# A change to a kernel

A Trainium2 kernel in raw Bass for eight cores. Each change is traced through the code before it is run; then its result is given, and at the end why.

## The inputs

From the reference program:

~~~python
kernel_name = 'mk_seq_postln_d1_jaxref_4096_a620c1'
def setup_inputs(seed: int = 0):
    np.random.seed(seed)
    _w = jnp.asarray
    def _L0_attn_setup():
        import jax, jax.numpy as jnp
        import numpy as np
        from jax import lax
        BLOCK_LEN = 128
        NEG_INF = -1000000000.0
        key = jax.random.key(seed)
        ks = jax.random.split(key, 8)
        N, L, Dm = (2, 8192, 4096)
        W, H, dh = (1024, 16, 64)
        s = lambda fan: 1.0 / np.sqrt(fan)
        return {'inputs': jax.random.normal(ks[0], (N, L, Dm), jnp.float32), 'conv_w': jax.random.normal(ks[1], (3, Dm, 3 * W), jnp.float32) * s(3 * Dm), 'conv_b': jnp.zeros((3 * W,), jnp.float32), 'wq': jax.random.normal(ks[2], (W, H, dh), jnp.float32) * s(W), 'bq': jnp.zeros((H, dh), jnp.float32), 'wk': jax.random.normal(ks[3], (W, H, dh), jnp.float32) * s(W), 'bk': jnp.zeros((H, dh), jnp.float32), 'wv': jax.random.normal(ks[4], (W, H, dh), jnp.float32) * s(W), 'bv': jnp.zeros((H, dh), jnp.float32), 'wo': jax.random.normal(ks[5], (H, dh, W), jnp.float32) * s(H * dh), 'bo': jnp.zeros((W,), jnp.float32), 'proj_w': jax.random.normal(ks[6], (W, Dm), jnp.float32) * s(W), 'proj_b': jnp.zeros((Dm,), jnp.float32)}
    _L0_attn_in = _L0_attn_setup()
    def _L0_ffn_setup():
        import jax, jax.numpy as jnp
        import numpy as np
        B, L, H, Dh, M = (4, 2048, 16, 256, 1024)
        D = H * Dh
        key = jax.random.key(seed)
        kx, ku, kd, kp = jax.random.split(key, 4)
        x = jax.random.normal(kx, (B, L, D), dtype=jnp.float32)
        up = jax.random.normal(ku, (H, Dh, M), dtype=jnp.float32)
        down = jax.random.normal(kd, (H, M, Dh), dtype=jnp.float32)
        perm = jax.random.permutation(kp, D)
        return {'x': x, 'up': up, 'down': down, 'perm': perm}
    _L0_ffn_in = _L0_ffn_setup()
    _d = {
        "L0_attn_inputs": _L0_attn_in["inputs"],
        "L0_attn_conv_w": _L0_attn_in["conv_w"],
        "L0_attn_conv_b": _L0_attn_in["conv_b"],
        "L0_attn_wq": _L0_attn_in["wq"],
        "L0_attn_bq": _L0_attn_in["bq"],
        "L0_attn_wk": _L0_attn_in["wk"],
        "L0_attn_bk": _L0_attn_in["bk"],
        "L0_attn_wv": _L0_attn_in["wv"],
        "L0_attn_bv": _L0_attn_in["bv"],
        "L0_attn_wo": _L0_attn_in["wo"],
        "L0_attn_bo": _L0_attn_in["bo"],
        "L0_attn_proj_w": _L0_attn_in["proj_w"],
        "L0_attn_proj_b": _L0_attn_in["proj_b"],
        "L0_ffn_up": _L0_ffn_in["up"],
        "L0_ffn_down": _L0_ffn_in["down"],
        "L0_ffn_perm": _L0_ffn_in["perm"],
    }
    _x0 = _d["L0_attn_inputs"]
    _d["L0_attn_inputs"] = jax.random.normal(jax.random.fold_in(jax.random.key(seed), 1), (1, 8192, 4096), dtype=_x0.dtype)
    del _x0
    return _d
~~~

## The kernel

This version passes the check below. Lines that stand in the diff are not repeated here, as marked.

~~~python
import numpy as np
import ml_dtypes
import concourse.bass as bass
import concourse.mybir as mybir
from contextlib import ExitStack
from concourse.bass_utils import run_bass_kernel_spmd
F32 = mybir.dt.float32
BF16 = mybir.dt.bfloat16
I32 = mybir.dt.int32
AF = mybir.ActivationFunctionType
ALU = mybir.AluOpType
AX = mybir.AxisListType
NCORE = 8
T = 1024
D = 4096
W = 1024
H = 16
CO = 3072
NB = 8
NG = 8
GROUPS = ([(c, g) for g in range(NG) for c in (0, 1)]
          + [(c, g) for c in range(2, 23) for g in range(NG)]
          + [(23, g) for g in (4, 5, 6, 7, 1, 2, 3, 0)])
LAST = {c: max(i for i, cg in enumerate(GROUPS) if cg[0] == c) for c in range(24)}
TAIL = len(GROUPS) - NG
EVAC0 = {LAST[c] + 2: c for c in range(23)}
EVAC1 = {LAST[c] + (3 if c else 2): c for c in range(23)}
SEMS = ['cset', 'ck', 'xst0', 'xst1', 'xst2', 'xst3', 'xst4',
        'wst0', 'wst1', 'wst2', 'wld',
        'dve_v', 'dve_t', 'dve_u', 'act_u', 'pe_u', 'act_a', 'dve_ev',
        'dve_const', 'dve_khz',
        'pe_qkv', 'act_qkv',
# ... lines 33 to 50 stand in the diff
    if hf and h < RELOAD:
        owner = H - 1 - (RELOAD - 1 - h)
        return WSLOT[owner % NW], (3 if owner >= NW else 2)
    return WSLOT[h % NW], (2 if h >= NW else 1)
def bf(t, o32, *shape):
    n = int(np.prod(shape))
    ap = t[:, o32:o32 + n // 2].bitcast(BF16)
    return fold(ap, shape)
def f32(t, o32, *shape):
    n = int(np.prod(shape))
    return fold(t[:, o32:o32 + n], shape)
def fold(ap, shape):
    if len(shape) == 1:
        return ap
    names = [f"d{i}" for i in range(len(shape))]
    return ap.rearrange("p (" + " ".join(names) + ") -> p " + " ".join(names),
                        **{n: s for n, s in zip(names, shape)})
class Mem:
    def __init__(self, nc, ent):
        self.nc = nc
        self.dram(nc)
        sb = lambda n, s, d: ent(nc.sbuf_tensor(n, s, d))
        self.c_ident = sb("c_ident", [128, 128], BF16)
        self.c_mask = sb("c_mask", [128, 128], BF16)
        self.c_perm = sb("c_perm", [128, 32], I32)
        self.c_convb = sb("c_convb", [128, 24], F32)
        self.c_bq = sb("c_bq", [128, 8], F32)
        self.c_bqs = sb("c_bqs", [128, 8], F32)
        self.c_bk = sb("c_bk", [128, 8], F32)
        self.c_bv = sb("c_bv", [128, 8], F32)
# ... lines 81 to 87 stand in the diff
        AR = sb("AR", [128, 52256], F32)
        AR1 = AR[:, 0:16384]
        AR2 = AR[:, 16384:32768]
        AR3 = AR[:, 32768:45056]
        SC = AR[:, 45056:49152]
        SC2 = AR[:, 49152:50720]
        self.PS = ent(nc.psum_tensor("PS", [128, 8, 512], F32))
        self.V = bf(AR, 0, 32, 4, 512)
        self.xstage5 = f32(AR, 32768, 5, 2, 2, 513)
        self.wstage = f32(AR, 45056, 3, 3, 512)
        self.U = bf(AR, 49664, 2, 4, 4, 128)
        self.Uf = bf(AR, 49664, 2, 4, 512)
        self.tsum = f32(AR, 51712, 512)
        self.half = sb("half", [128, 512], F32)[:, :]
        self.qh = bf(AR1, 0, 8, 1024)
        self.khLz = f32(AR1, 4096, 4096)
        self.khHz = f32(AR1, 8192, 4096)
        self.khL = bf(AR1, 4096, 8, 1024)
        self.khH = bf(AR1, 8192, 8, 1024)
        self.vh = bf(AR1, 12288, 8, 1024)
        self.R = f32(AR, 0, NR, 2, 512)
        self.Wring = bf(AR, 24576, NW, 4096)
        self.Wup = bf(AR, 24576, NW, 2, 2, 1024)[:, :, 0, :, :]
# ... lines 111 to 123 stand in the diff
        self.pw = bf(AR2, 0, 4, 8, 1024)
        self.qkv = bf(AR3, 0, 24, 1024)
# ... lines 126 to 145 stand in the diff
        self.d_wk = ein("wk", [W, W], F32)
        self.d_wv = ein("wv", [W, W], F32)
        self.d_bq = ein("bq", [128, 8], F32)
        self.d_bk = ein("bk", [128, 8], F32)
# ... lines 150 to 170 stand in the diff
           + [('k', m, tt) for m in range(8) for tt in range(2)]
           + [('v', b, mh) for b in range(NB) for mh in range(2)])
def tensor_prog(t, M, S):
    for i, (c, g) in enumerate(GROUPS):
        t.wait_ge(S['act_u'], i + 1)
        t.wait_ge(S['dve_u'], i + 1)
        if c < 2:
            t.wait_ge(S['dve_v'], 2 * g + 2)
        elif i == 0 or GROUPS[i - 1][0] != c:
            t.wait_ge(S['dve_ev'], 2 * (c - 1))
        for k in range(4):
            for j, u in enumerate((0, 2, 3, 1)):
                mm = t.matmul(M.bank((c % 2) * 4 + j), M.U[:, i % 2, u, k, :],
                              M.V[:, g * 4 + k, j, :],
                              start=(i % 8 == 0 and k == 0) if c > 1 else (g == 0 and k == 0),
                              stop=(i == LAST[c] and k == 3))
        mm.then_inc(S['pe_u'], 1)
    for i, (kind, a, b) in enumerate(QKV_SEQ):
        if i == 0:
            t.wait_ge(S['wld'], 16)
            t.wait_ge(S['dve_ev'], 46)
        if i == 16:
            t.wait_ge(S['wld'], 32)
        if i == 32:
            t.wait_ge(S['wld'], 48)
            t.wait_ge(S['dve_ev'], 48)
        if i >= 2:
            t.wait_ge(S['act_qkv'], i - 1)
        for k in range(8):
            if kind == 'q':
                l, r = M.wq[:, k, a * 128:(a + 1) * 128], M.qkv[:, k, b * 512:(b + 1) * 512]
            elif kind == 'k':
                l, r = M.wk[:, k, a * 128:(a + 1) * 128], M.qkv[:, 8 + k, b * 512:(b + 1) * 512]
            else:
                l, r = M.qkv[:, 16 + k, a * 128:(a + 1) * 128], M.wv[:, k, b * 512:(b + 1) * 512]
            mm = t.matmul(M.bank(i % 2), l, r, start=(k == 0), stop=(k == 7))
        mm.then_inc(S['pe_qkv'], 1)
    def scores(it):
        b, hg, pr = it // 2, it % 2, it % 2
        sc8 = M.scores(pr).rearrange("p (j n) -> p j n", j=8)
        if it >= 2:
            t.wait_ge(S['act_exp'], it - 1)
        for hl in range(8):
            h = hg * 8 + hl
            kh = M.khH if h % 2 else M.khL
            t.matmul(sc8[:, hl, :], M.qh[:, h // 2, b * 128:(b + 1) * 128],
                     kh[:, h // 2, b * 128:(b + 1) * 128],
                     start=(hl % 4 == 0), stop=False)
        for hl in range(8):
            mm = t.matmul(sc8[:, hl, :], M.c_ident[:, :], M.c_mask[:, :],
                          start=False, stop=(hl % 4 == 3))
# ... lines 222 to 232 stand in the diff
        for hl in range(8):
            mm = t.transpose(M.ptbank[pr][:, hl * 128:(hl + 1) * 128],
# ... lines 235 to 243 stand in the diff
            mm = t.matmul(ob[off:off + 64, hl // 2, :],
                          M.vh[:, b, h * 64:(h + 1) * 64], M.pT4[:, pr, hl, :],
# ... lines 246 to 251 stand in the diff
        for kc in range(8):
            mm = t.matmul(M.PS[:, 1, mo:mo + 1], M.wo[:, kc, mo * 128:(mo + 1) * 128],
                          M.c_bvb[:, kc:kc + 1], start=(kc == 0), stop=(kc == 7))
    mm.then_inc(S['pe_bvwo'], 1)
    for i in range(16):
        m, tt = i // 2, i % 2
        if i == 0:
            t.wait_ge(S['dve_bvwo'], 1)
        if i >= 2:
            t.wait_ge(S['act_wo'], i - 1)
        for c in range(8):
            mm = t.matmul(M.bank(i % 2), M.wo[:, c, m * 128:(m + 1) * 128],
                          M.o[:, c, tt * 512:(tt + 1) * 512],
                          start=(c == 0), stop=(c == 7))
        mm.then_inc(S['pe_wo'], 1)
    def fin_mean(k, bank):
        t.wait_ge(S['act_fq'], k + 1)
        t.matmul(M.bank(bank), M.c_onesf[0:64, :], M.half[0:64, :],
                 start=True, stop=True).then_inc(S['pe_fm'], 1)
    def fin_sq(k, bank):
        if bank == 7:
            t.wait_ge(S['dve_f'], 4 * k + 1)
        t.matmul(M.bank(bank), M.c_onesf[64:128, :], M.half[64:128, :],
                 start=True, stop=True).then_inc(S['pe_fe'], 1)
    def colsums(s, q, first, last):
        for j in range(2):
            t.matmul(M.PS[0:64, 6, :], M.c_ones[:, :], s[:, j, :],
                     start=(first and j == 0), stop=(last and j == 1))
        for j in range(2):
            mm = t.matmul(M.PS[64:128, 6, :], M.c_ones[:, :], q[:, j, :],
                          start=(first and j == 0), stop=(last and j == 1),
                          tile_position=(0, 64))
        return mm
    def stats(p):
        t.wait_ge(S['act_sq'], p + 1)
        if p == 16:
            t.wait_ge(S['act_fq'], 1)
# ... lines 289 to 299 stand in the diff
            mm = t.matmul(M.bank(i % 4), M.pw[:, n // 8, k, (n % 8) * 128:(n % 8 + 1) * 128],
                          M.ao[:, k, hf * 512:(hf + 1) * 512],
                          start=(k == 0), stop=(k == 7))
        mm.then_inc(S['pe_pj'], 1)
        if i % 2 and i >= 5:
            stats((i - 5) // 2)
        if i == 39:
            fin_mean(0, 4)
            fin_sq(0, 5)
    def up(n):
        slot, load = wslot(n)
        t.wait_ge(S[f'wl{slot}'], 16 * load)
        t.wait_ge(S['dve_yp'], n + 1)
        if n == 0:
            t.wait_ge(S['dve_s1'], 64)
        for mp in range(4):
            turn = 4 * n + mp
            if turn >= 2:
                t.wait_ge(S['act_g'], turn - 1)
            for m in range(2):
                col = (2 * mp + m) * 128
                for kc in range(2):
                    mm = t.matmul(M.bank(2 * (turn % 2) + m),
                                  M.Wup[:, slot, kc, col:col + 128], M.yp[:, n % 4, kc, :],
                                  start=(kc == 0), stop=(kc == 1))
            mm.then_inc(S['pe_up'], 1)
    def down(n):
        slot, _ = wslot(n)
        t.wait_ge(S['act_g'], 4 * n + 4)
        if n == 0:
            t.wait_ge(S['dve_f'], 3)
        else:
            t.wait_ge(S['dve_s2'], n)
        for dh in range(2):
            for mc in range(8):
                mm = t.matmul(M.bank(4 + dh), M.Wdn[:, slot, mc, dh * 128:(dh + 1) * 128],
                              M.hid[:, n % 2, mc, :], start=(mc == 0), stop=(mc == 7))
        mm.then_inc(S['pe_dn'], 1)
    def stats2(n):
        t.wait_ge(S['act_c'], n + 1)
        if n % 16 == 0:
            t.wait_ge(S['act_fq'], 2 + n // 16)
        colsums(M.sstat[:, 0, :, :], M.sstat[:, 1, :, :],
                n % 16 == 0, n % 16 == 15).then_inc(S['pe_s2'], 1)
    up(0)
    stats(30)
    stats(31)
    for n in range(NT):
        if n + 1 < NT:
            up(n + 1)
        if n == 1:
            fin_sq(1, 7)
        if n == 17:
            fin_mean(2, 7)
        down(n)
        if n == 0:
            fin_mean(1, 7)
        if n == 17:
            fin_sq(2, 7)
        if n >= 1:
            stats2(n - 1)
    stats2(NT - 1)
    t.wait_ge(S['act_g'], 4 * NT)
# ... lines 363 to 369 stand in the diff
    wst = [S[f'wst{n}'] for n in range(3)]
    def inputs(xg):
        v.wait_ge(xst[xg % 5], 16 * (xg // 5 + 1))
        e, o = M.xstage5[:, xg % 5, :, 0, :], M.xstage5[:, xg % 5, :, 1, :]
        e0, e1, o0, o1 = e[:, :, 0:512], e[:, :, 1:513], o[:, :, 0:512], o[:, :, 1:513]
        out = M.V[:, 2 * xg:2 * xg + 2, :, :]
        v.tensor_sub(out[:, :, 0, :], e0, e1)
        v.tensor_add(out[:, :, 1, :], o0, e1)
        v.tensor_sub(out[:, :, 2, :], e1, o0)
        v.tensor_sub(out[:, :, 3, :], o1, o0).then_inc(S['dve_v'], 1)
    nt = 0
    gathered = M.qkv.rearrange("p c (b r n) -> p c b r n", b=8, r=2)
    def half_out(c, sign, r, last_u):
        nonlocal nt
        ps = [M.bank((c % 2) * 4 + j) for j in range(4)]
        v.wait_ge(S['act_a'], c + 1)
        v.wait_ge(S['dve_u'], last_u)
        v.wait_ge(S['dve_ev'], 2 * c + r)
        v.scalar_tensor_tensor(M.tsum, ps[2], sign, M.half,
                               ALU.mult, ALU.add).then_inc(S['dve_t'], 1)
        nt += 1
        v.wait_ge(S['dve_t'], nt)
        v.tensor_add(gathered[:, c, :, r, :],
                     M.tsum.rearrange("p (b n) -> p b n", b=8),
                     ps[3 if r else 0].rearrange("p (b n) -> p b n", b=8)
                     ).then_inc(S['dve_ev'], 1)
    for i, (c, g) in enumerate(GROUPS):
        if c == 0:
            inputs(2 * g)
        if c == 1:
            inputs(2 * g + 1)
        w = M.wstage[:, i % 3, :, :]
        v.wait_ge(wst[i % 3], 16 * (i // 3 + 1))
        if i:
            v.wait_ge(S['dve_u'], i)
        n_out = sum(e < i for e in EVAC0) + sum(e < i for e in EVAC1)
        if n_out:
            v.wait_ge(S['dve_ev'], n_out)
        v.tensor_add(M.tsum, w[:, 0, :], w[:, 1, :]).then_inc(S['dve_t'], 1)
        nt += 1
        if i >= 2:
            v.wait_ge(S['pe_u'], i - 1)
        v.wait_ge(S['dve_t'], nt)
        v.tensor_add(M.Uf[:, i % 2, 2, :], M.tsum, w[:, 2, :])
        v.tensor_sub(M.Uf[:, i % 2, 3, :], M.tsum, w[:, 2, :]).then_inc(S['dve_u'], 1)
        if i in EVAC0:
            half_out(EVAC0[i], 0.5, 0, i + 1)
        if i in EVAC1:
            half_out(EVAC1[i], -0.5, 1, i + 1)
    v.wait_ge(S['pe_u'], TAIL + 5)
    v.memset(M.khLz[64:128, :], 0).then_inc(S['dve_khz'], 1)
    v.wait_ge(S['pe_u'], TAIL + 6)
    v.memset(M.khHz[0:64, :], 0).then_inc(S['dve_khz'], 1)
    half_out(23, 0.5, 0, len(GROUPS))
    half_out(23, -0.5, 1, len(GROUPS))
    def row_max(it):
        v.wait_ge(S['pe_sc'], it + 1)
        v.reduce_max(M.nmx[:, it % 2:it % 2 + 1], M.scores(it % 2), axis=AX.X,
                     negate=True).then_inc(S['dve_red'], 1)
    row_max(0)
    for it in range(16):
        pr = it % 2
        v.wait_ge(S['act_exp'], it + 1)
        if it:
            v.wait_ge(S['dve_p'], it)
        v.reduce_sum(M.ssum8, M.p[:, pr, :, :], axis=AX.X).then_inc(S['dve_soft'], 1)
        v.wait_ge(S['dve_soft'], 2 * it + 1)
        v.reciprocal(M.rec8, M.ssum8).then_inc(S['dve_soft'], 1)
        v.wait_ge(S['dve_soft'], 2 * it + 2)
        v.tensor_mul(M.p[:, pr, :, :], M.p[:, pr, :, :],
                     M.rec8.unsqueeze(2).broadcast_to([128, 8, 128])).then_inc(S['dve_p'], 1)
        if it < 15:
            row_max(it + 1)
        v.wait_ge(S['pe_tp'], it + 1)
        if it >= 2:
            v.wait_ge(S['pe_o'], it - 1)
        v.tensor_copy(M.pT2[:, pr, :].bitcast(I32),
                      M.ptbank[pr].bitcast(I32)).then_inc(S['dve_pt'], 1)
    v.wait_ge(S['pe_bvwo'], 1)
    v.scalar_tensor_tensor(M.c_bvwo[:, :], M.PS[:, 1, 0:8], 1.0, M.c_bo[:, :],
                           ALU.mult, ALU.add).then_inc(S['dve_bvwo'], 1)
    two = lambda ap: ap.unsqueeze(1).broadcast_to([128, 2, 512])
    def fin(k, bank_m, bank_e):
        mean, rstd = M.mean[:, k % 2, :], M.rstd[:, k % 2, :]
        v.wait_ge(S['pe_fm'], k + 1)
        v.tensor_copy(mean, M.bank(bank_m)).then_inc(S['dve_f'], 1)
        v.wait_ge(S['dve_f'], 4 * k + 1)
        v.tensor_mul(rstd, mean, mean).then_inc(S['dve_f'], 1)
        v.wait_ge(S['pe_fe'], k + 1)
        v.wait_ge(S['dve_f'], 4 * k + 2)
        v.tensor_sub(rstd, M.bank(bank_e), rstd).then_inc(S['dve_f'], 1)
    def fin_rstd(k):
        rstd = M.rstd[:, k % 2, :]
        v.wait_ge(S['act_sd'], k + 1)
        v.reciprocal(rstd, rstd).then_inc(S['dve_f'], 1)
# ... lines 465 to 471 stand in the diff
        v.tensor_mul(r, r, two(M.rstd[:, hf, :])).then_inc(S['dve_n'], 1)
        if n >= 4:
            v.wait_ge(S['pe_up'], 4 * (n - 3))
        v.wait_ge(S['dve_n'], 2 * n + 2)
        v.tensor_copy(M.yp[:, n % 4, :, :], r).then_inc(S['dve_yp'], 1)
    def add(n):
        r = M.R[:, n % NR, :, :]
        v.wait_ge(S['pe_dn'], n + 1)
        v.wait_ge(S['dve_yp'], n + 1)
        v.tensor_add(r, M.PS[:, 4:6, :], r).then_inc(S['dve_s2'], 1)
    def lnout(u):
        hf = u // 16
        r = M.R[:, u % NR, :, :]
        v.wait_ge(S['act_c'], u + 1)
        v.wait_ge(S['dve_s2'], u + 1)
        v.wait_ge(S['dve_f'], 4 * (2 + hf) + 4)
        v.tensor_sub(r, r, two(M.mean[:, hf, :])).then_inc(S['dve_lt'], 1)
        v.wait_ge(S['dve_lt'], u + 1)
        v.tensor_mul(r, r, two(M.rstd[:, hf, :])).then_inc(S['dve_lo'], 1)
# ... lines 491 to 502 stand in the diff
        if i == 46:
            fin_rstd(0)
        if i in (50, 54, 58):
            norm((i - 50) // 4)
    for n in range(NT):
        if n == 17:
            fin(2, 7, 7)
        add(n)
        if n == 0:
            fin(1, 7, 7)
        if n == 3:
            fin_rstd(1)
        if n == 18:
            fin_rstd(2)
        if n + 3 < NT:
            norm(n + 3)
        if n >= 19:
            lnout(n - 19)
    lnout(13)
    lnout(14)
    lnout(15)
    fin(3, 0, 1)
    fin_rstd(3)
    for u in range(16, NT):
        lnout(u)
def scalar_prog(s, M, S):
    wst = [S[f'wst{n}'] for n in range(3)]
    def half(c):
        s.wait_ge(S['pe_u'], LAST[c] + 1)
        if c >= 1:
            s.wait_ge(S['dve_ev'], 2 * c)
        s.activation(M.half, M.bank((c % 2) * 4 + 1), AF.Identity,
                     bias=M.c_convb[:, c:c + 1], scale=0.5).then_inc(S['act_a'], 1)
    for i, (c, g) in enumerate(GROUPS):
        s.wait_ge(wst[i % 3], 16 * (i // 3 + 1))
# ... lines 538 to 544 stand in the diff
            half(EVAC0[i])
    half(23)
    s.wait_ge(S['dve_const'], 2)
    for i, (kind, a, b) in enumerate(QKV_SEQ):
        bk, cols = M.bank(i % 2), slice(b * 512, (b + 1) * 512)
        s.wait_ge(S['pe_qkv'], i + 1)
        if kind == 'q':
            op = s.activation(M.qh[:, a, cols], bk, AF.Identity,
                              bias=M.c_bqs[:, a:a + 1], scale=0.125)
        elif kind == 'k':
            s.activation(M.khL[0:64, a, cols], bk[0:64, :], AF.Identity,
                         bias=M.c_bk[0:64, a:a + 1])
            op = s.activation(M.khH[64:128, a, cols], bk[64:128, :], AF.Identity,
                              bias=M.c_bk[64:128, a:a + 1])
        else:
            op = s.activation(M.vh[:, a, cols], bk, AF.Identity)
        op.then_inc(S['act_qkv'], 1)
    def exp(it):
        s.wait_ge(S['dve_red'], it + 1)
        if it >= 2:
# ... lines 565 to 578 stand in the diff
        s.wait_ge(S['pe_wo'], i + 1)
        s.activation(M.ao[:, m, tt * 512:(tt + 1) * 512], M.bank(i % 2),
                     AF.Identity, bias=M.c_bvwo[:, m:m + 1]).then_inc(S['act_wo'], 1)
    def fin_copy(k):
        if k < 2:
            s.wait_ge(S['pe_st'], 16 * (k + 1))
        else:
            s.wait_ge(S['pe_s2'], 16 * (k - 1))
        if k >= 1:
            s.wait_ge(S['pe_fe'], k)
        s.activation(M.half, M.bank(6), AF.Identity,
                     scale=1.0 / (64 * D)).then_inc(S['act_fq'], 1)
    def fin_sqrt(k):
        rstd = M.rstd[:, k % 2, :]
        s.wait_ge(S['dve_f'], 4 * k + 3)
        s.activation(rstd, rstd, AF.Sqrt, bias=M.c_eps[:, :]).then_inc(S['act_sd'], 1)
    for p in range(32):
# ... lines 596 to 603 stand in the diff
        if p == 21:
            fin_sqrt(0)
    def gelu(n):
        for mp in range(4):
            s.wait_ge(S['pe_up'], 4 * n + mp + 1)
            if n >= 2:
                s.wait_ge(S['pe_dn'], n - 1)
            s.activation(M.hid[:, n % 2, 2 * mp:2 * mp + 2, :],
                         M.PS[:, 2 * (mp % 2):2 * (mp % 2) + 2, :],
                         AF.Gelu).then_inc(S['act_g'], 1)
    gelu(0)
    fin_copy(1)
    gelu(1)
    for n in range(NT):
        if n == 16:
            fin_copy(2)
        if n + 2 < NT:
            gelu(n + 2)
        if n == 1:
            fin_sqrt(1)
        if n == 17:
            fin_sqrt(2)
        s.wait_ge(S['dve_s2'], n + 1)
        if n >= 1:
            s.wait_ge(S['pe_s2'], n)
        s.activation(M.sstat[:, 0, :, :], M.R[:, n % NR, :, :], AF.Identity)
        s.activation(M.sstat[:, 1, :, :], M.R[:, n % NR, :, :],
                     AF.Square).then_inc(S['act_c'], 1)
    fin_copy(3)
    fin_sqrt(3)
def gpsimd_prog(g, M, S):
    g.memset(M.c_ones[:, :], 1.0).then_inc(S['cset'], 1)
    g.memset(M.c_onesf[:, :], 1.0).then_inc(S['cset'], 1)
# ... lines 637 to 644 stand in the diff
        g.wait_ge(S['pe_u'], TAIL + 1 + n)
        if n:
            g.wait_ge(S['wld'], 16 * n)
        g.dma_start(dst, wmat(src)).then_inc(S['wld'], 16)
# ... lines 649 to 670 stand in the diff
        if u >= 8:
            g.wait_ge(S[f'sct{u % 8}'], 32 * (u // 8))
        for j in range(2):
            g.indirect_dma_start(
                M.out[hf][:, :],
                bass.IndirectOffsetOnAxis(ap=M.c_perm[:, 2 * h + j:2 * h + j + 1], axis=0),
# ... lines 677 to 704 stand in the diff
        scatter(u)
    for n in range(8):
        g.wait_ge(S[f'sct{n}'], 32 * 4)
def sync_prog(y, M, S):
    xst = [S[f'xst{n}'] for n in range(5)]
    wst = [S[f'wst{n}'] for n in range(3)]
    def inputs(xg):
        if xg >= 5:
            y.wait_ge(S['dve_v'], xg - 4)
        y.dma_start(M.xstage5[:, xg % 5, :, :, :], M.xeo[xg, :, :, :, :]).then_inc(xst[xg % 5], 16)
    for i, (c, g) in enumerate(GROUPS):
        if c < 2:
            inputs(2 * g + c)
        if i >= 3:
# ... lines 719 to 740 stand in the diff
    M = Mem(nc, es.enter_context)
    S = {n: es.enter_context(nc.semaphore(n)) for n in SEMS}
    with nc.Block() as block:
        @block.tensor
        def _(t):
            tensor_prog(t, M, S)
        @block.vector
        def _(v):
            vector_prog(v, M, S)
        @block.scalar
        def _(s):
            scalar_prog(s, M, S)
        @block.gpsimd
        def _(g):
            gpsimd_prog(g, M, S)
        @block.sync
        def _(y):
            sync_prog(y, M, S)
    return nc
def kernel(**inputs):
    x = np.ascontiguousarray(
        np.asarray(inputs["L0_attn_inputs"], np.float32).reshape(8192, D))
    gpad = np.zeros((8320, D), np.float32)
    gpad[1:8193] = x
    tok = np.arange(T).reshape(NB, 64, 2).transpose(0, 2, 1).reshape(-1)
    order = tok[:128]
    causal = order[:, None] >= order[None, :]
    mask = np.where(causal, np.float32(0.0), np.float32(-1e9))
    ident = np.eye(128, dtype=ml_dtypes.bfloat16)
    def get(n, *shape):
        return np.asarray(inputs["L0_" + n], np.float32).reshape(*shape)
    def cols(n, c):
        return np.ascontiguousarray(get(n, c, 128).T)
    common = {
        "conv_w": np.ascontiguousarray(
            get("attn_conv_w", 3, NG, 4, 128, 24, 128)[[0, 2, 1]]
            .transpose(4, 1, 3, 0, 2, 5)).reshape(24, NG, 128, 3, 512),
        "conv_b": cols("attn_conv_b", 24),
        "wq": np.ascontiguousarray(get("attn_wq", W, W)),
        "wk": np.ascontiguousarray(get("attn_wk", W, W)),
        "wv": np.ascontiguousarray(get("attn_wv", W, W)),
        "bq": cols("attn_bq", 8),
        "bk": cols("attn_bk", 8),
# ... lines 784 to 792 stand in the diff
            axis=2)),
        "perm": np.ascontiguousarray(np.asarray(inputs["L0_ffn_perm"], np.int32).reshape(32, 128).T),
        "mask": mask.astype(ml_dtypes.bfloat16),
        "ident": ident,
    }
    in_maps = []
    for c in range(NCORE):
# ... lines 800 to 807 stand in the diff
    full = np.empty((8192, D), np.float32)
    for c in range(NCORE):
        for n in range(2):
            full[c * T + tok[n * 512:(n + 1) * 512]] = res.results[c][f"out{n}"].T
    return full.reshape(1, 8192, D)
~~~

## The check

Each version is built for the chip and then run in the instruction-level simulator with its race detector on. The run must end, and the outputs must be finite and agree with the reference within bounds. A version can fail by a data race, a semaphore race, a deadlock, NaN or inf, wrong values, a read of memory that it has not written, or a refusal by the build. The simulator fills memory that was never written with NaN and refuses most reads of bytes that still belong to an earlier tile.

## Change 1, to the kernel above

~~~diff
--- before.py
+++ after.py
@@ -33,18 +33,18 @@
         'pe_sc', 'dve_red', 'act_exp', 'dve_soft', 'dve_p', 'pe_tp', 'dve_pt',
         'pe_o', 'act_o',
         'pe_bvwo', 'dve_bvwo', 'pe_wo', 'act_wo',
-        'pw0', 'pw1', 'pw2', 'pw3', 'xs0', 'xs1', 'xs2', 'yst0', 'yst1', 'yst2',
+        'pwg0', 'pwg1', 'pwg2', 'pe_pw', 'act_pw', 'xs0', 'xs1', 'xs2', 'yst0', 'yst1', 'yst2',
         'pe_pj', 'dve_s1', 'act_sq', 'pe_st',
         'act_fq', 'pe_fm', 'pe_fe', 'dve_f', 'act_sd',
         'dve_n', 'dve_yp', 'pe_up', 'act_g', 'pe_dn', 'dve_s2', 'act_c', 'pe_s2',
         'dve_lo', 'dve_lt']
-SEMS += [f'wl{n}' for n in range(9)] + [f'gat{n}' for n in range(8)]
+SEMS += [f'wl{n}' for n in range(9)] + [f'yl{n}' for n in range(8)]
 SEMS += [f'sct{n}' for n in range(8)]
 TASKS = [(h, 0) for h in range(H)] + [(h, 1) for h in range(H - 1, -1, -1)]
 NT = len(TASKS)
 NR = 24
 NW = 9
-WSLOT = (4, 5, 8, 0, 1, 2, 3, 6, 7)
+WSLOT = (8, 0, 1, 2, 3, 6, 7, 4, 5)
 RELOAD = H - NW
 def wslot(t):
     h, hf = TASKS[t]
@@ -81,7 +81,6 @@
         self.c_bvb = sb("c_bvb", [128, 8], BF16)
         self.c_bvwo = sb("c_bvwo", [128, 8], F32)
         self.c_bo = sb("c_bo", [128, 8], F32)
-        self.c_projb = sb("c_projb", [128, 32], F32)
         self.c_ones = sb("c_ones", [128, 64], BF16)
         self.c_onesf = sb("c_onesf", [128, 128], F32)
         self.c_eps = sb("c_eps", [128, 1], F32)
@@ -111,13 +110,13 @@
         self.Wdn = bf(AR, 24576, NW, 2, 8, 256)[:, :, 1, :, :]
         self.yp = bf(AR, 43008, 4, 2, 512)
         self.hid = bf(AR, 45056, 2, 8, 512)
-        self.mean = f32(AR, 49152, 2, 512)
-        self.rstd = f32(AR, 50176, 2, 512)
-        self.sstat = bf(AR, 51200, 2, 2, 512)
-        self.xstage = f32(AR, 45056, 3, 2, 512)
-        self.s1 = f32(AR, 10240, 3, 2, 512)
-        self.s1bf = bf(AR, 13312, 2, 2, 512)
-        self.sqbf = bf(AR, 14336, 2, 2, 512)
+        self.mean = f32(AR, 49168, 2, 512)
+        self.rstd = f32(AR, 50192, 2, 512)
+        self.sstat = bf(AR, 51216, 2, 2, 512)
+        self.xstage = f32(AR, 45056, 3, 2, 513)
+        self.s1 = f32(AR, 32768, 3, 2, 512)
+        self.s1bf = bf(AR, 48144, 2, 2, 512)
+        self.sqbf = bf(AR, 51216, 2, 2, 512)
         self.wq = bf(AR2, 0, 8, 1024)
         self.wk = bf(AR2, 4096, 8, 1024)
         self.wv = bf(AR2, 8192, 8, 1024)
@@ -126,20 +125,22 @@
         self.o = bf(AR3, 0, 8, 1024)
         self.ao = bf(AR3, 4096, 8, 1024)
         self.wo = bf(AR3, 8192, 8, 1024)
-        self.p = bf(AR, 48128, 2, 8, 128)
+        self.p = bf(AR, 48144, 2, 8, 128)
+        self.pwstage = bf(AR, 50720, 3, 1024)
         self.pT4 = bf(SC2, 512, 2, 8, 128)
         self.pT2 = bf(SC2, 512, 2, 1024)
         self.nmx = f32(SC2, 1536, 8)
         self.ssum8 = f32(SC2, 1544, 8)
         self.rec8 = f32(SC2, 1552, 8)
         self.flat = self.PS[:, :, :].rearrange("p b n -> p (b n)")
+        self.pwbank = self.PS[:, 6, :].bitcast(BF16)
         self.ptbank = [self.PS[:, 4, :].bitcast(BF16),
                        self.PS[:, 7, :].bitcast(BF16)]
     def dram(self, nc):
         def ein(n, s, d):
             return nc.dram_tensor(n, s, d, kind="ExternalInput")
         self.xeo = ein("xeo", [16, 128, 2, 2, 513], F32)
-        self.xT = ein("xT", [2, 16, 128, 2, 512], F32)
+        self.xT = [ein(f"xT{n}", [D, 513], F32) for n in range(2)]
         self.conv_w = ein("conv_w", [24, NG, 128, 3, 512], F32)
         self.conv_b = ein("conv_b", [128, 24], F32)
         self.d_wq = ein("wq", [W, W], F32)
@@ -150,21 +151,18 @@
         self.d_bv = ein("bv", [128, 8], F32)
         self.d_wo = ein("wo", [W, W], F32)
         self.d_bo = ein("bo", [128, 8], F32)
-        self.d_pw = ein("proj_w", [4, 128, 8, 1024], F32)
-        self.d_pb = ein("proj_b", [128, 32], F32)
+        self.d_pw = ein("proj_w", [D, W], F32)
         self.d_ffn = ein("ffn", [H, 128, 4096], F32)
         self.d_perm = ein("perm", [128, 32], I32)
         self.d_mask = ein("mask", [128, 128], BF16)
         self.d_ident = ein("ident", [128, 128], BF16)
         self.out = [nc.dram_tensor(f"out{n}", [D, 512], F32, kind="ExternalOutput")
                     for n in range(2)]
-        self.y = [nc.dram_tensor(f"y{n}", [D, 512], F32, kind="Internal")
-                  for n in range(2)]
-        self.y_r = [t.ap().rearrange("(c p) n -> p c n", p=128) for t in self.y]
+        self.y = nc.dram_tensor("y", [H, 128, 2, 512], F32, kind="Internal")
     def bank(self, b):
         return self.PS[:, b, :]
-    def obank(self, pr):
-        return self.PS[:, 6 if pr else 5, :].rearrange("p (j n) -> p j n", j=4)
+    def obank(self):
+        return self.PS[:, 5, :].rearrange("p (j n) -> p j n", j=4)
     def scores(self, pr):
         return self.flat[:, pr * 1024:(pr + 1) * 1024]
 QKV_SEQ = ([('q', m, tt) for m in range(8) for tt in range(2)]
@@ -222,11 +220,20 @@
         mm.then_inc(S['pe_sc'], 1)
     t.wait_ge(S['act_qkv'], 48)
     t.wait_ge(S['dve_khz'], 2)
+    def project(n):
+        t.wait_ge(S[f'pwg{n % 3}'], 16 * (n // 3 + 1))
+        if n:
+            t.wait_ge(S['act_pw'], n)
+        for k in range(8):
+            mm = t.transpose(M.pwbank[:, k * 128:(k + 1) * 128],
+                             M.pwstage[:, n % 3, k * 128:(k + 1) * 128], M.c_ident[:, :])
+        mm.then_inc(S['pe_pw'], 1)
     scores(0)
     for it in range(16):
         b, hg, pr = it // 2, it % 2, it % 2
         if it < 15:
             scores(it + 1)
+        project(2 * it)
         t.wait_ge(S['dve_p'], it + 1)
         if it >= 2:
             t.wait_ge(S['dve_pt'], it - 1)
@@ -235,9 +242,9 @@
                              M.p[:, pr, hl, :], M.c_ident[:, :])
         mm.then_inc(S['pe_tp'], 1)
         t.wait_ge(S['dve_pt'], it + 1)
-        if it >= 2:
-            t.wait_ge(S['act_o'], it - 1)
-        ob = M.obank(pr)
+        if it >= 1:
+            t.wait_ge(S['act_o'], it)
+        ob = M.obank()
         for hl in range(8):
             h = hg * 8 + hl
             off = (h % 2) * 64
@@ -246,6 +253,7 @@
                           start=True, stop=True,
                           tile_position=(0, 64) if h % 2 else None)
         mm.then_inc(S['pe_o'], 1)
+        project(2 * it + 1)
     t.wait_ge(S['act_o'], 16)
     t.wait_ge(S['wld'], 64)
     for mo in range(8):
@@ -289,11 +297,10 @@
         colsums(M.s1bf[:, p % 2, :, :], M.sqbf[:, p % 2, :, :],
                 p % 16 == 0, p % 16 == 15).then_inc(S['pe_st'], 1)
     t.wait_ge(S['act_wo'], 16)
+    t.wait_ge(S['act_pw'], 32)
     t.wait_ge(S['cset'], 3)
     for i in range(64):
         hf, n = i // 32, i % 32
-        if hf == 0 and n % 8 == 0:
-            t.wait_ge(S[f'pw{n // 8}'], 16)
         if i >= 4:
             t.wait_ge(S['dve_s1'], i - 3)
         for k in range(8):
@@ -363,7 +370,7 @@
     fin_mean(3, 0)
     fin_sq(3, 1)
 def vector_prog(v, M, S):
-    v.wait_ge(S['ck'], 144)
+    v.wait_ge(S['ck'], 128)
     v.tensor_scalar_mul(M.c_bqs[:, :], M.c_bq[:, :], 0.125).then_inc(S['dve_const'], 1)
     v.tensor_copy(M.c_bvb[:, :], M.c_bv[:, :]).then_inc(S['dve_const'], 1)
     xst = [S[f'xst{n}'] for n in range(5)]
@@ -465,7 +472,10 @@
     def norm(n):
         hf = n // 16
         r = M.R[:, n % NR, :, :]
-        v.wait_ge(S[f'gat{n % 8}'], 32 * (n // 8 + 1))
+        if n < 16:
+            v.wait_ge(S['dve_s1'], 2 * n + 2)
+        else:
+            v.wait_ge(S[f'yl{n % 8}'], 16 * (n // 8 - 1))
         v.wait_ge(S['dve_f'], 4 * hf + 4)
         v.tensor_sub(r, r, two(M.mean[:, hf, :])).then_inc(S['dve_n'], 1)
         v.wait_ge(S['dve_n'], 2 * n + 1)
@@ -491,12 +501,16 @@
     for i in range(64):
         p, j = i // 2, i % 2
         v.wait_ge(S['pe_pj'], i + 1)
-        v.wait_ge(S[f'xs{p % 3}'], 16 * (p // 3 + 1))
-        if j == 0 and p >= 3:
-            v.wait_ge(S[f'yst{p % 3}'], 16 * (p // 3))
-            v.wait_ge(S['act_sq'], p - 2)
-        v.scalar_tensor_tensor(M.s1[:, p % 3, j, :], M.bank(i % 4),
-                               M.c_projb[:, i % 32:i % 32 + 1], M.xstage[:, p % 3, j, :],
+        v.wait_ge(S[f'xs{p % 3}'], 32 * (p // 3 + 1))
+        if p < 16:
+            dst = M.R[:, p, j, :]
+        else:
+            dst = M.s1[:, p % 3, j, :]
+            if j == 0 and p >= 19:
+                v.wait_ge(S[f'yst{p % 3}'], 16 * ((p - 16) // 3))
+                v.wait_ge(S['act_sq'], p - 2)
+        v.scalar_tensor_tensor(dst, M.bank(i % 4), M.xstage[:, p % 3, j, 512:513],
+                               M.xstage[:, p % 3, j, 0:512],
                                ALU.add, ALU.add).then_inc(S['dve_s1'], 1)
         if i == 42:
             fin(0, 4, 5)
@@ -538,7 +552,7 @@
         if i >= 2:
             s.wait_ge(S['pe_u'], i - 1)
         if i == 0:
-            s.wait_ge(S['ck'], 144)
+            s.wait_ge(S['ck'], 128)
         s.activation(M.Uf[:, i % 2, 0:2, :], M.wstage[:, i % 3, 0:2, :],
                      AF.Identity).then_inc(S['act_u'], 1)
         if i in EVAC0:
@@ -565,14 +579,21 @@
             s.wait_ge(S['pe_tp'], it - 1)
         s.activation(M.p[:, it % 2, :, :].rearrange("p a b -> p (a b)"), M.scores(it % 2),
                      AF.Exp, bias=M.nmx[:, it % 2:it % 2 + 1]).then_inc(S['act_exp'], 1)
+    def project(n):
+        s.wait_ge(S['pe_pw'], n + 1)
+        s.activation(M.pw[:, n // 8, :, (n % 8) * 128:(n % 8 + 1) * 128],
+                     M.pwbank.rearrange("p (k n) -> p k n", k=8),
+                     AF.Identity).then_inc(S['act_pw'], 1)
     exp(0)
     for it in range(16):
-        b, hg, pr = it // 2, it % 2, it % 2
+        b, hg = it // 2, it % 2
         if it < 15:
             exp(it + 1)
+        project(2 * it)
         s.wait_ge(S['pe_o'], it + 1)
         s.activation(M.o[:, hg * 4:(hg + 1) * 4, b * 128:(b + 1) * 128],
-                     M.obank(pr), AF.Identity).then_inc(S['act_o'], 1)
+                     M.obank(), AF.Identity).then_inc(S['act_o'], 1)
+        project(2 * it + 1)
     s.wait_ge(S['dve_bvwo'], 1)
     for i in range(16):
         m, tt = i // 2, i % 2
@@ -596,8 +617,9 @@
         s.wait_ge(S['dve_s1'], 2 * p + 2)
         if p >= 2:
             s.wait_ge(S['pe_st'], p - 1)
-        s.activation(M.s1bf[:, p % 2, :, :], M.s1[:, p % 3, :, :], AF.Identity)
-        s.activation(M.sqbf[:, p % 2, :, :], M.s1[:, p % 3, :, :],
+        src = M.R[:, p, :, :] if p < 16 else M.s1[:, p % 3, :, :]
+        s.activation(M.s1bf[:, p % 2, :, :], src, AF.Identity)
+        s.activation(M.sqbf[:, p % 2, :, :], src,
                      AF.Square).then_inc(S['act_sq'], 1)
         if p == 16:
             fin_copy(0)
@@ -637,8 +659,7 @@
     g.memset(M.c_eps[:, :], 1e-5).then_inc(S['cset'], 1)
     for dst, src in [(M.c_ident, M.d_ident), (M.c_mask, M.d_mask),
                      (M.c_perm, M.d_perm), (M.c_convb, M.conv_b), (M.c_bq, M.d_bq),
-                     (M.c_bk, M.d_bk), (M.c_bv, M.d_bv), (M.c_bo, M.d_bo),
-                     (M.c_projb, M.d_pb)]:
+                     (M.c_bk, M.d_bk), (M.c_bv, M.d_bv), (M.c_bo, M.d_bo)]:
         g.dma_start(dst[:, :], src[:, :]).then_inc(S['ck'], 16)
     wmat = lambda d: d.ap().rearrange("(c p) m -> p c m", p=128)
     for n, (dst, src) in enumerate([(M.wq, M.d_wq), (M.wk, M.d_wk), (M.wv, M.d_wv)]):
@@ -649,22 +670,24 @@
     g.wait_ge(S['pe_qkv'], 48)
     g.wait_ge(S['wld'], 48)
     g.dma_start(M.wo, wmat(M.d_wo)).then_inc(S['wld'], 16)
-    for n in range(4):
-        g.dma_start(M.pw[:, n, :, :], M.d_pw[n, :, :, :]).then_inc(S[f'pw{n}'], 16)
+    rows = lambda n: bass.IndirectOffsetOnAxis(ap=M.c_perm[:, n:n + 1], axis=0)
+    def residual(p):
+        hf = p // 16
+        if p >= 3:
+            g.wait_ge(S['dve_s1'], 2 * (p - 2))
+        for j in range(2):
+            g.indirect_dma_start(M.xstage[:, p % 3, j, :], None, M.xT[hf][:, :],
+                                 rows(2 * (p % 16) + j)).then_inc(S[f'xs{p % 3}'], 16)
+    for n in range(32):
+        if n >= 3:
+            g.wait_ge(S['pe_pw'], n - 2)
+        g.indirect_dma_start(M.pwstage[:, n % 3, :], None, M.d_pw[:, :],
+                             rows(n)).then_inc(S[f'pwg{n % 3}'], 16)
+        if n >= 29:
+            residual(n - 29)
     def weights(n):
         slot, _ = wslot(n)
         g.dma_start(M.Wring[:, slot, :], M.d_ffn[TASKS[n][0], :, :]).then_inc(S[f'wl{slot}'], 16)
-    def gather(n):
-        h, hf = TASKS[n]
-        if n >= 8:
-            g.wait_ge(S['dve_yp'], n - 7)
-        if n >= NR:
-            g.wait_ge(S[f'sct{(n - NR) % 8}'], 32 * ((n - NR) // 8 + 1))
-        for j in range(2):
-            g.indirect_dma_start(
-                M.R[:, n % NR, j, :], None, M.y[hf][:, :],
-                bass.IndirectOffsetOnAxis(ap=M.c_perm[:, 2 * h + j:2 * h + j + 1], axis=0)
-            ).then_inc(S[f'gat{n % 8}'], 16)
     def scatter(u):
         h, hf = TASKS[u]
         g.wait_ge(S['dve_lo'], u + 1)
@@ -677,28 +700,25 @@
                 M.R[:, u % NR, j, :], None).then_inc(S[f'sct{u % 8}'], 16)
     g.wait_ge(S['pe_wo'], 16)
     weights(0)
-    weights(1)
-    weights(2)
+    for p in range(3, 32):
+        residual(p)
+        if p == 30:
+            g.wait_ge(S['pe_pj'], 56)
+            weights(1)
+            weights(2)
+    g.wait_ge(S['pe_pj'], 64)
+    for n in range(3, 7):
+        weights(n)
     for n in range(3):
-        g.wait_ge(S[f'yst{n}'], 16 * (6 if n == 0 else 5))
-    for n in range(8):
-        gather(n)
-    for n in range(3):
-        g.wait_ge(S[f'yst{n}'], 16 * (11 if n < 2 else 10))
-    g.wait_ge(S['pe_pj'], 64)
-    for n in range(3, 9):
-        weights(n)
-    g.wait_ge(S['pe_st'], 32)
+        g.wait_ge(S[f'yst{n}'], 16 * (6 if n == 1 else 5))
+    weights(7)
+    weights(8)
     for n in range(NT):
         g.wait_ge(S['pe_dn'], n + 1)
         if n + NW < H:
             weights(n + NW)
         if n >= 16 and n - 16 < RELOAD:
             weights(n + NW)
-        if n + 8 < NT and n < 16:
-            gather(n + 8)
-        if 20 <= n and n + 4 < NT:
-            gather(n + 4)
         if n >= 19:
             scatter(n - 19)
     for u in range(13, NT):
@@ -719,22 +739,18 @@
             y.wait_ge(S['act_u'], i - 2)
             y.wait_ge(S['dve_u'], i - 2)
         y.dma_start(M.wstage[:, i % 3, :, :], M.conv_w[c, g, :, :, :]).then_inc(wst[i % 3], 16)
-    def residual(p):
-        if p >= 3:
-            y.wait_ge(S['dve_s1'], 2 * (p - 2))
-        y.dma_start(M.xstage[:, p % 3, :, :],
-                    M.xT[p // 16, p % 16, :, :, :]).then_inc(S[f'xs{p % 3}'], 16)
-    y.wait_ge(S['act_u'], len(GROUPS))
-    y.wait_ge(S['dve_u'], len(GROUPS))
-    for p in range(3):
-        residual(p)
-    for p in range(32):
-        if p + 3 < 32:
-            residual(p + 3)
+    for p in range(16, 32):
         y.wait_ge(S['dve_s1'], 2 * p + 2)
-        c = 2 * (p % 16)
-        y.dma_start(M.y_r[p // 16][:, c:c + 2, :],
+        y.dma_start(M.y[p - 16, :, :, :],
                     M.s1[:, p % 3, :, :]).then_inc(S[f'yst{p % 3}'], 16)
+    y.wait_ge(S['pe_pj'], 64)
+    for n in range(3):
+        y.wait_ge(S[f'yst{n}'], 16 * (6 if n == 1 else 5))
+    for n in range(16, NT):
+        if n >= NR:
+            y.wait_ge(S[f'sct{(n - NR) % 8}'], 32 * ((n - NR) // 8 + 1))
+        y.dma_start(M.R[:, n % NR, :, :],
+                    M.y[TASKS[n][0], :, :, :]).then_inc(S[f'yl{n % 8}'], 16)
 def build_nc():
     nc = bass.Bass("TRN2", target_bir_lowering=False)
     es = ExitStack()
@@ -784,9 +800,7 @@
         "bv": cols("attn_bv", 8),
         "wo": np.ascontiguousarray(get("attn_wo", W, W)),
         "bo": cols("attn_bo", 8),
-        "proj_w": np.ascontiguousarray(
-            get("attn_proj_w", 8, 128, 4, 1024).transpose(2, 1, 0, 3)),
-        "proj_b": cols("attn_proj_b", 32),
+        "proj_w": np.ascontiguousarray(get("attn_proj_w", W, D).T),
         "ffn": np.ascontiguousarray(np.concatenate(
             [get("ffn_up", H, 2, 128, 1024).transpose(0, 2, 1, 3).reshape(H, 128, 2048),
              get("ffn_down", H, 8, 128, 256).transpose(0, 2, 1, 3).reshape(H, 128, 2048)],
@@ -800,8 +814,10 @@
         m = dict(common)
         xc = gpad[c * T:c * T + 1026].reshape(513, 2, 16, 2, 128)
         m["xeo"] = np.ascontiguousarray(xc.transpose(2, 4, 3, 1, 0))
-        xt = x[c * T + tok].reshape(2, 512, 16, 2, 128)
-        m["xT"] = np.ascontiguousarray(xt.transpose(0, 2, 4, 3, 1))
+        for n in range(2):
+            xt = x[c * T + tok[n * 512:(n + 1) * 512]].T
+            m[f"xT{n}"] = np.ascontiguousarray(
+                np.concatenate([xt, get("attn_proj_b", D, 1)], axis=1))
         in_maps.append(m)
     nc = build_nc()
     res = run_bass_kernel_spmd(nc, in_maps, core_ids=list(range(NCORE)))
~~~

### Trace

1. Hunks in order.
- SEMS: `pw0..3` and `gat*` go; `pwg0..2`, `pe_pw`, `act_pw` and `yl0..7` arrive. `WSLOT` becomes `(8, 0, 1, 2, 3, 6, 7, 4, 5)`.
- Mem: `c_projb` goes; `mean`, `rstd`, `sstat`, `xstage` (513 wide), `s1`, `s1bf`, `sqbf` and `p` move; `pwstage` and `pwbank` (bank 6) are new.
- DRAM: `xT` becomes two [4096, 513] tensors, `proj_w` [D, W], `y` [16, 128, 2, 512]; `obank` is bank 5 only.
- Tensor: `project(n)` twice per `it`; `act_o` wait tightened; `act_pw` wait before the projection.
- Vector: `ck` 128; `norm` waits `dve_s1` or `yl`; projection outputs go to `R` for p < 16, else `s1`.
- Scalar: `project(n)` copies bank 6 to `pw`; statistics read `R` or `s1`.
- GpSimd: gathers of `pw` rows and residual rows; y gathers removed; the weight order and its waits change, and `pe_st` 32 goes.
- Sync: residual loads go; y stores for p 16..31; reloads of `R`.
- Host: layouts follow.

2. Addresses in words per partition. `R` is 0..24576, 1024 per slot. `pw` is 16384..32768. `Wring` slot s starts at 24576 + 2048s: slots 4 and 5 are 32768..36864, slots 6 and 7 cover `ao`, slot 8 is 40960..43008 in `wo`. `s1` is 32768..35840, inside `o` and inside slots 4 and 5. `xstage` is 45056..48134, `p` and `s1bf` 48144..49168, `mean` 49168..50192, `rstd` 50192..51216, `sqbf` and `sstat` 51216..52240, `pwstage` 50720..52256, which is exactly AR's end. The allocation itself does not grow.

3. Does `pwstage` hit live convolution data? It covers part of `U` and `tsum`. The gathers follow `g.wait_ge(S['pe_qkv'], 48)`; TensorE got there past `dve_ev` 48, so VectorE has finished with `tsum`. It is free.

4. Can `project` deadlock? For it=0 TensorE runs scores 0 and 1, project(0) (no `act_pw` wait), the transposes, the output, then project(1) waiting `act_pw` 1. ScalarE runs exp(0), exp(1), project(0), output copy, project(1). For it=7, project(14) wants `act_pw` 14, given by project(13) at ScalarE's it=6. For it=15, project(31) wants 31, given by project(30). Gather n=3 wants `pe_pw` 1; n=31 wants 29. Every wait looks backward.

5. Is bank 6 safe? Eight bf16 transposes fill 2048 bytes. ScalarE reads only after `pe_pw` n+1 and TensorE rewrites after `act_pw` n. `obank` is now single-buffered, closed by `t.wait_ge(S['act_o'], it)`. The statistics use of bank 6 follows `act_pw` 32.

6. Values: `pwstage` holds row `perm[n*128+p]`; the transpose puts W on partitions and permuted channels on columns, as the projection's left operand needs. The residual row carries the bias at 512, read as an fp32 [128,1] scalar. Sums over channels do not depend on order. Tasks 0..15 have h=n, so `R[p]` is the right tile; `M.y[p - 16]` is read back by h. The fp32-to-bf16 gather is issued from GpSimd, where the Trainium skill places casting DMAs.

7. `xs` counts: two gathers give 32 per trip. p=3 waits 64 on xs0, and residual(3) was issued after `dve_s1` 2, meaning p=0 had been read. p=31 waits xs1 at 352, and residual(31) waits `dve_s1` 58, the end of p=28. These agree.

8. `R[0..15]` overwritten by `norm` while ScalarE reads it for statistics? `norm` waits `dve_f` 4, which derives from `pe_st` 16 and so from `act_sq` 16. Ordered.

9. `hid` over `s1bf`: `hid[1]` is 47104..49152. gelu(1) waits `pe_up` 5, from up(1), which TensorE issues after stats(31). The Trainium skill says matmuls complete in program order, so the reads are over. `sstat` over `sqbf` is likewise behind `dve_s2` 1 and `pe_dn` 1.

10. Reloads: n=16..23 write words 16384..24576, the old `pw[0..1]`, after `pe_pj` 64. n=24 writes slot 0 after sct0 reaches 32, and norm(24) comes at VectorE's n=21, after lnout(0) at n=19, so no cycle. yl0 holds 16 then 32, and the second load follows the first's use.

11. Early weights: weights(0) takes slot 8 after `pe_wo` 16. weights(1), (2) take slots 0 and 1, `pw[2]`; its last user is i=55, closed by `g.wait_ge(S['pe_pj'], 56)`. weights(3..6) take slots 2, 3, 6, 7 after 64. All closed.

12. weights(7) and weights(8) take slots 4 and 5, all of `s1`. Who still reads `s1`? Sync's stores: p=16,19,...,31 make six on yst1 (96), five on the others (80); those counts match the wait. The other reader is ScalarE: `src = M.R[:, p, :, :] if p < 16 else M.s1[:, p % 3, :, :]`, read twice per p. For p=31 the source is words 33792..34816, in slot 4; p=30 is at 32768, also slot 4; p=29 is at 34816, in slot 5.

13. Does any wait order those ScalarE reads before the weight DMA? yst1=96 follows the p=31 store, which waited `dve_s1` 64. VectorE at p=31 had waited `act_sq` 29, covering ScalarE's p ≤ 28. `pe_pj` 64 comes from i=63, before stats(29); the preceding stats(28) waited `act_sq` 29 as well. So GpSimd's knowledge stops at `act_sq` 29. The y store and ScalarE's read of p=31 are siblings behind `dve_s1` 64, and the store's completion says nothing of ScalarE. ScalarE's p=31 even waits `pe_st` 30, from stats(29), issued after the `pe_pj` 64 matmul.

14. Could queue order help? GpSimd issues weights(3..6) before, which takes time but synchronises nothing. The old `g.wait_ge(S['pe_st'], 32)`, which would imply `act_sq` 32, is removed, and nothing printed between `pe_pj` 64 and `weights(7)` waits on ScalarE or on statistics. The suspicion stands: a DMA write over `s1` unordered with ScalarE's reads for p=29..31.

15. Weighing: the attention-phase changes, counts and layouts close. The open place is `weights(7)`/`weights(8)` into slots 4 and 5 against ScalarE's last `s1` reads. In time the store's latency may often hide it, but no chain orders it, and the race detector is on. No deadlock or earlier fault was found; the forecast is a data race.

Verdict before the run: it fails with a data race (chance of passing: 18 in 100).

### Result

The version failed with a data race.

~~~text
RaceCondition: Single-core race (core 0)
WRITE(AR) without proper synchronization with prior op READ(AR) which is Activation instruction #426, but this WRITE is only synchronized with Activation instructions through #420. The current op is SDMA packets on SWDGE queue 0 (qPoolDynamic) engines 0,1,2,3,4,5,6,7,8,9,10,11,12,13,14,15 (#115 on engine 0).
Prior Instruction I-11227 : ACT Activation out=[dt.bfloat16@AR_set+103456:[[104512, 128], [1, 1024]]] in=[dt.float32@AR_set+33792:[[52256, 128], [1, 1024]], 0, 1, 0] func=ActivationFunctionType.Square  update:S[act_sq]++1
Current Instruction I-12033 :  PL DMACopy out=[dt.bfloat16@AR_set+65536:[[104512, 128], [1, 4096]]] in=[dt.float32@ffn_set+3670016:[[4096, 128], [1, 4096]]] queue=qPoolDynamic mode=Copy oob_is_err=True cce_op=AluOpType.bypass single_packet=False ant_dge_precooked=False  update:S[wl4]+=16
~~~

## Trying a fix

Steps 12 and 13 of the trace found this. Activation #426 is p=31's Square at word 33792; the write at bf16 offset 65536 is word 32768, `weights(7)` in slot 4, ordered only through #420, p=28's Square. GpSimd needs `act_sq` 32, which also covers `weights(8)`.

~~~diff
--- before.py
+++ after.py
@@ -712,4 +712,5 @@
     for n in range(3):
         g.wait_ge(S[f'yst{n}'], 16 * (6 if n == 1 else 5))
+    g.wait_ge(S['act_sq'], 32)
     weights(7)
     weights(8)
~~~

The last Square raises `act_sq` to 32, so both ScalarE reads of every `s1` buffer precede the loads of slots 4 and 5. The `yst` waits still cover the stores. ScalarE reaches p=31 needing only `pe_st` 30, which stats(29) gives before up(0), and up(0) needs only `weights(0)`, so no cycle forms. The count never exceeds 32. The remaining risk is a second race or wrong values that the first message hid. Chance of passing: 87 in 100.

The patched version passed the check.

The run confirms that `act_sq` 32 closes the race; the patched version was not run on a chip. The patch cures the fault: of this overlap it gives up only the loads of slots 4 and 5 beside ScalarE's last `s1` reads. The forecast's "up(0) needs only `weights(0)`" is false: up(0) also waits for `dve_yp` 1, `dve_s1` 64 and `act_g` counts, none behind the new wait. Its "needing only `pe_st` 30" is false too: at p=31 ScalarE also waits for `dve_s1` 64, which is not behind the new wait either. The code shows no other place to mend.

## Why change 1 failed

The deciding rule, that engines run in parallel and are ordered only by semaphores, is the Trainium skill's (The Big Picture). A chip could therefore get corrupted statistics for p=29..31. Before the change `s1` lay at 10240, in `R` slots 10..12, whose loop gathers came after `g.wait_ge(S['pe_st'], 32)`; the change moved the buffer under slots 4 and 5 and removed that wait.

The trace in hindsight. The forecast of a data race was right. Step 1 slips in one word: it lists `xstage` among the buffers that move, but `xstage` still starts at 45056 and only widens to 513, which changes nothing later. Step 13 decided it, by following `yst` and `pe_pj` 64 back to `act_sq` 29. Steps 12 and 14 hold too: the addresses match the report, and the removed `pe_st` 32 wait is named. The first run settles slot 4 with p=31. Slot 5 with p=29 was not reported, but the patched version's single added wait stands before both loads.

To carry over. When a change moves a buffer under memory that a later DMA reuses, list every reader of the buffer and trace the DMA's waits back to each one's last read; a wait on one reader's completion, here the y store, does not by itself order another engine's reads.
